# A change to a kernel

A Trainium2 kernel in Tile for eight cores. Each change is traced through the code before it is run; then its result is given, and at the end why.

## The inputs

From the reference program:

~~~python
kernel_name = 'mk_conv_preact_d2_conv_nchw512_f38dea'
~~~

The reference program's inputs, by name, type and shape, before any split over the cores:

~~~text
x: bfloat16 [8, 512, 32, 32]
L0_conv_Wq: bfloat16 [512, 512]
L0_conv_bq: bfloat16 [512]
L0_conv_Wk: bfloat16 [512, 512]
L0_conv_bk: bfloat16 [512]
L0_conv_Wv: bfloat16 [512, 512]
L0_conv_bv: bfloat16 [512]
L1_conv_weight: bfloat16 [512, 512, 3, 3]
L1_conv_bias: bfloat16 [512]
L1_conv_mask_weight: bfloat16 [512]
L1_conv_filter: bfloat16 [512, 1]
~~~

## The kernel

This version passes the check below.

~~~python
import concourse.bass as bass
import concourse.tile as tile
from concourse import mybir
from concourse.kernels.custom_comms.operand import get_peer_info
from concourse.libnrt import PhysicalAddress, logical_to_physical_core_id
F32 = mybir.dt.float32
BF16 = mybir.dt.bfloat16
ALU = mybir.AluOpType
ACT = mybir.ActivationFunctionType
AX = mybir.AxisListType
def input_shard_spec():
    return {
        "x": (("core_a", "core_b", "hbm"), None, None, None),
        "L1_conv_weight": ("hbm", ("core_a", "core_b"), None, None),
    }
def kernel(tc, ins, outs):
    nc = tc.nc
    out = outs[0]
    x = ins["x"]
    PE, DVE, SC, GP = nc.tensor, nc.vector, nc.scalar, nc.gpsimd
    with (
        tc.sbuf_pool(name="const", bufs=1) as cp,
        tc.sbuf_pool(name="big", bufs=1) as bp,
        tc.sbuf_pool(name="work", bufs=2) as wp,
                tc.psum_pool(name="ps_g", bufs=1) as ps_g,
    ):
        xb = bp.tile([128, 4, 1024], BF16, tag="xb", name="xb")
        xv = x.rearrange("o (t p) h w -> p (o t) (h w)", p=128)
        for ct in range(4):
            nc.sync.dma_start(out=xb[:, ct, :], in_=xv[:, ct, :])
        wnat = bp.tile([128, 3, 4, 512], BF16, tag="wnat", name="wnat")
        WI = {"Wk": 0, "Wq": 1, "Wv": 2}
        def load_w(n):
            nc.sync.dma_start(out=wnat[:, WI[n]], in_=ins["L0_conv_" + n].rearrange("(t p) i -> p t i", p=128))
        load_w("Wk")
        vecs = cp.tile([32, 128], BF16, name="vecs")
        GP.memset(vecs[:], 0.0)
        for i, n in enumerate(("L0_conv_bq", "L0_conv_bk", "L1_conv_bias", "L1_conv_mask_weight")):
            nc.scalar.dma_start(out=vecs[4 * i:4 * i + 4, :], in_=ins[n].rearrange("(t p) -> t p", p=128))
        nc.scalar.dma_start(out=vecs[16:20, :], in_=ins["L1_conv_filter"].rearrange("(t p) o -> t (p o)", p=128))
        load_w("Wq")
        load_w("Wv")
        bvb = cp.tile([128, 512], BF16, name="bvb")
        nc.sync.dma_start(out=bvb[:], in_=ins["L0_conv_bv"][:].partition_broadcast(128))
        wcn = bp.tile([128, 2, 128 * 9], BF16, tag="wcn", name="wcn")
        nc.sync.dma_start(out=wcn[:], in_=ins["L1_conv_weight"].rearrange("(t p) i a b -> p t (i a b)", p=128))
        ident = cp.tile([128, 128], BF16, name="ident")
        GP.memset(ident[:], 1.0)
        GP.affine_select(out=ident[:], in_=ident[:], compare_op=ALU.is_equal, fill=0.0, base=0,
                         pattern=[[-1, 128]], channel_multiplier=1)
        gm = cp.tile([128, 128], F32, name="gm")
        gmv = gm[:].rearrange("p (g i) -> p g i", i=16)
        GP.memset(gm[:], 1.0 / 16.0)
        GP.affine_select(out=gmv, in_=gmv, compare_op=ALU.is_ge, fill=0.0, base=0,
                         pattern=[[-16, 8], [0, 16]], channel_multiplier=1)
        GP.affine_select(out=gmv, in_=gmv, compare_op=ALU.is_ge, fill=0.0, base=15,
                         pattern=[[16, 8], [0, 16]], channel_multiplier=-1)
        nhalf = cp.tile([128, 4], F32, name="nhalf")
        GP.memset(nhalf[:], -0.5)
        V = bp.tile([128, 8, 8, 66], BF16, tag="V", name="V")
        GP.memset(V[:, :, :, 64:66], 1.0)
        ixi = cp.tile([128, 32], mybir.dt.int32, name="ixi")
        GP.iota(ixi[:], pattern=[[1, 32]], base=1, channel_multiplier=0)
        ix = cp.tile([128, 32], F32, name="ix")
        GP.tensor_copy(out=ix[:], in_=ixi[:])
        ixd = cp.tile([128, 2, 16], F32, name="ixd")
        GP.tensor_copy(out=ixd[:], in_=ix[:].rearrange("p (t q) -> p q t", q=2))
        W1 = cp.tile([128, 256], F32, name="W1")
        GP.tensor_copy(out=W1[:].rearrange("p (r w) -> p r w", w=32), in_=ix[:, None, :].to_broadcast([128, 8, 32]))
        W2 = cp.tile([128, 256], F32, name="W2")
        GP.tensor_copy(out=W2[:].rearrange("p (r w) -> p r w", w=32), in_=ix[:, 0:8, None].to_broadcast([128, 8, 32]))
        W3 = cp.tile([128, 4, 2], F32, name="W3")
        for k in range(4):
            GP.memset(W3[:, k, :], 1024.0 * k)
        me1 = cp.tile([128, 2, 4], F32, name="me1")
        acs = cp.tile([128, 2], F32, name="acs")
        x1 = bp.tile([128, 4, 1024], BF16, name="x1")
        scr = x1[:, 0, :]
        SC.activation(out=scr, in_=xb[:, 1, :], func=ACT.Identity, scale=1.0 / 1024.0, accum_out=me1[:, 0, 1:2])
        SC.activation(out=scr, in_=xb[:, 1, :], func=ACT.Square, scale=1.0 / 32.0, accum_out=me1[:, 1, 1:2])
        SC.activation(out=scr[:, 0:512], in_=xb[:, 3, 512:1024], func=ACT.Identity, scale=1.0 / 1024.0,
                      accum_out=acs[:, 0:1])
        SC.activation(out=scr[:, 0:512], in_=xb[:, 3, 512:1024], func=ACT.Square, scale=1.0 / 32.0,
                      accum_out=acs[:, 1:2])
        for ct in (0, 2):
            st = wp.tile([128, 2, 6], F32, tag="st1", name="st1")
            for h in range(2):
                DVE.bn_stats(out=st[:, h, :], in_=xb[:, ct, 512 * h:512 * h + 512])
            mv = wp.tile([128, 2], F32, tag="mv1", name="mv1")
            DVE.bn_aggr(out=mv[:], in_=st[:].rearrange("p a b -> p (a b)"))
            DVE.scalar_tensor_tensor(out=me1[:, 1, ct:ct + 1], in0=mv[:, 0:1], scalar=mv[:, 0:1], in1=mv[:, 1:2],
                                     op0=ALU.mult, op1=ALU.add)
            DVE.tensor_copy(out=me1[:, 0, ct:ct + 1], in_=mv[:, 0:1])
        st3 = wp.tile([128, 6], F32, tag="st3", bufs=1, name="st3")
        DVE.bn_stats(out=st3[:], in_=xb[:, 3, 0:512])
        mv3 = wp.tile([128, 2], F32, tag="mv3", bufs=1, name="mv3")
        DVE.bn_aggr(out=mv3[:], in_=st3[:])
        DVE.scalar_tensor_tensor(out=mv3[:, 1:2], in0=mv3[:, 0:1], scalar=mv3[:, 0:1], in1=mv3[:, 1:2],
                                 op0=ALU.mult, op1=ALU.add)
        DVE.scalar_tensor_tensor(out=me1[:, :, 3], in0=mv3[:], scalar=0.5, in1=acs[:], op0=ALU.mult, op1=ALU.add)
        gp1 = ps_g.tile([128, 2, 4], F32, tag="g", name="gp1")
        PE.matmul(gp1[:].rearrange("p a b -> p (a b)"), lhsT=gm[:], rhs=me1[:].rearrange("p a b -> p (a b)"),
                  start=True, stop=True)
        v1 = cp.tile([128, 4], F32, name="v1")
        DVE.tensor_copy(out=v1[:], in_=gp1[:, 0, :])
        DVE.tensor_tensor(out=v1[:], in0=v1[:], in1=gp1[:, 0, :], op=ALU.mult)
        DVE.tensor_tensor(out=v1[:], in0=gp1[:, 1, :], in1=v1[:], op=ALU.subtract)
        DVE.tensor_scalar(out=v1[:], in0=v1[:], scalar1=0.0, scalar2=1e-5, op0=ALU.max, op1=ALU.add)
        a1 = cp.tile([128, 4], F32, name="a1")
        GP.tensor_tensor(out=a1[:], in0=v1[:], in1=nhalf[:], op=ALU.pow)
        b1 = cp.tile([128, 4], F32, name="b1")
        DVE.scalar_tensor_tensor(out=b1[:], in0=gp1[:, 0, :], scalar=-1.0, in1=a1[:], op0=ALU.mult, op1=ALU.mult)
        tn = bp.tile([128, 4, 1024], BF16, tag="tn", name="tn")
        def norm1(hf):
            sl = slice(512 * hf, 512 * hf + 512)
            for ct in range(4):
                DVE.tensor_scalar(out=tn[:, ct, sl], in0=xb[:, ct, sl], scalar1=a1[:, ct:ct + 1],
                                  scalar2=b1[:, ct:ct + 1], op0=ALU.mult, op1=ALU.add)
        wTt = bp.tile([128, 3, 4, 512], BF16, tag="wT", name="wTt")
        wT = {n: wTt[:, i] for n, i in WI.items()}
        Kn = bp.tile([128, 4, 1024], BF16, tag="Kn", name="Kn")
        Ks = bp.tile([128, 4, 1024], BF16, tag="Ks", name="Ks")
        Q = bp.tile([128, 4, 1024], BF16, tag="Q", name="Q")
        Pt = bp.tile([128, 4, 1024], BF16, tag="Pt", name="Pt")
        rec = cp.tile([128, 4, 8, 2], F32, name="rec")
        wg = bp.tile([128, 8, 16 * 256], BF16, name="wg")
        Uloc = bp.tile([128, 4, 4, 256], BF16, tag="Ul", name="Uloc")
        wtmp = bp.tile([128, 8192], F32, tag="big32", name="wtmp")
        G = wtmp[:, 0:2304].rearrange("p (k o) -> p k o", o=256)
        with (
            tc.psum_pool(name="ps_s", bufs=2) as ps_s,
            tc.psum_pool(name="ps_m", bufs=1) as ps_m,
            tc.psum_pool(name="ps_o", bufs=2) as ps_o,
        ):
            turn = [0]
            def mt(shape, dt, name):
                turn[0] += 1
                if turn[0] % 2:
                    return ps_g.tile(shape, dt, tag="g", name=name)
                return ps_m.tile(shape, dt, tag="m", name=name)
            def transpose_w(n):
                for cp2 in range(2):
                    pt = ps_s.tile([128, 2, 1024], BF16, tag="s", name="pt")
                    for c in range(2):
                        ci = 2 * cp2 + c
                        for mo in range(4):
                            PE.transpose(pt[:, c, 128 * mo:128 * mo + 128], wnat[:, WI[n], mo, 128 * ci:128 * ci + 128],
                                         ident[:])
                    for c in range(2):
                        SC.copy(out=wT[n][:, 2 * cp2 + c, :], in_=pt[:, c, 0:512])
            def proj_chain(pm, n, mo, hf):
                for ci in range(4):
                    PE.matmul(pm, lhsT=wT[n][:, ci, 128 * mo:128 * mo + 128], rhs=tn[:, ci, 512 * hf:512 * hf + 512],
                              start=ci == 0, stop=ci == 3)
            def k_evac(pm, mo, hf):
                sl = slice(512 * hf, 512 * hf + 512)
                SC.activation(out=Kn[:, mo, sl], in_=pm, func=ACT.Identity, bias=bk[:, mo:mo + 1], scale=1.0)
                DVE.tensor_copy(out=Ks[64:128, mo, sl], in_=Kn[0:64, mo, sl])
                DVE.tensor_copy(out=Ks[0:64, mo, sl], in_=Kn[64:128, mo, sl])
            def q_evac(pm, mo, hf):
                DVE.tensor_scalar(out=Q[:, mo, 512 * hf:512 * hf + 512], in0=pm, scalar1=bq[:, mo:mo + 1], scalar2=None,
                                  op0=ALU.add)
            def k_proj2(hf, mp):
                pm = ps_s.tile([128, 2, 512], F32, tag="s", name="pmk")
                for i in range(2):
                    proj_chain(pm[:, i], "Wk", 2 * mp + i, hf)
                for i in range(2):
                    k_evac(pm[:, i], 2 * mp + i, hf)
            def k_proj(hf, mo):
                pm = mt([128, 512], F32, "pm")
                proj_chain(pm[:], "Wk", mo, hf)
                k_evac(pm[:], mo, hf)
            def q_proj(hf, mo):
                pm = mt([128, 512], F32, "pm")
                proj_chain(pm[:], "Wq", mo, hf)
                q_evac(pm[:], mo, hf)
            def v_proj(j):
                pm = mt([128, 512], F32, "pm")
                for ci in range(4):
                    PE.matmul(pm[:], lhsT=tn[:, ci, 128 * j:128 * j + 128], rhs=wT["Wv"][:, ci, :],
                              start=ci == 0, stop=ci == 3)
                DVE.tensor_tensor(out=V[:, j, :, 0:64], in0=pm[:].rearrange("p (h d) -> p h d", d=64),
                                  in1=bvb[:].rearrange("p (h d) -> p h d", d=64), op=ALU.add)
            wv = wcn[:].rearrange("p t (i k) -> p t i k", k=9)
            def conv_w_transpose(t0):
                if True:
                    n = min(4, 9 - t0)
                    pt = mt([128, 4, 256], BF16, "ptc")
                    for t in range(n):
                        for h in range(2):
                            PE.transpose(pt[:, t, 128 * h:128 * h + 128], wv[:, h, :, t0 + t], ident[:])
                    SC.activation(out=G[:, t0:t0 + n, :], in_=pt[:, 0:n, :], func=ACT.Copy, scale=0.25)
            def conv_w_transform():
                Gv = G.rearrange("p (y x) o -> p y x o", x=3)
                A = wtmp[:, 2304:5376].rearrange("p (a x o) -> p a x o", a=4, x=3)
                T = wtmp[:, 5376:6400].rearrange("p (a o) -> p a o", a=4)
                T3 = T[:, 0:3]
                GP.tensor_tensor(out=T3, in0=Gv[:, 0], in1=Gv[:, 2], op=ALU.add)
                GP.tensor_tensor(out=A[:, 1], in0=T3, in1=Gv[:, 1], op=ALU.add)
                GP.tensor_tensor(out=A[:, 2], in0=T3, in1=Gv[:, 1], op=ALU.subtract)
                GP.tensor_scalar(out=A[:, 0], in0=Gv[:, 0], scalar1=2.0, scalar2=1.0, op0=ALU.mult, op1=ALU.mult)
                GP.tensor_scalar(out=A[:, 3], in0=Gv[:, 2], scalar1=2.0, scalar2=1.0, op0=ALU.mult, op1=ALU.mult)
                GP.tensor_tensor(out=T, in0=A[:, :, 0], in1=A[:, :, 2], op=ALU.add)
                GP.tensor_tensor(out=Uloc[:, 1], in0=T, in1=A[:, :, 1], op=ALU.add)
                GP.tensor_tensor(out=Uloc[:, 2], in0=T, in1=A[:, :, 1], op=ALU.subtract)
                GP.tensor_scalar(out=Uloc[:, 0], in0=A[:, :, 0], scalar1=2.0, scalar2=1.0, op0=ALU.mult, op1=ALU.mult)
                GP.tensor_scalar(out=Uloc[:, 3], in0=A[:, :, 2], scalar1=2.0, scalar2=1.0, op0=ALU.mult, op1=ALU.mult)
                with tc.collective(replica_groups=[list(range(8))], shared_outs=[wg[:]], sems=1) as cc:
                    (recv,) = cc.sems
                    inc = cc.remote_dma_broadcast_einops(wg[:], Uloc[:].rearrange("p b a o -> p (b a o)"),
                                                         remote_sem=recv, repeat="R p f -> S p R f")
                    cc.wait_inc(recv, inc, acquire=[wg[:]])
            ots, stile = {}, {}
            def qk(u, t):
                ct, j = order[u]
                tk = slice(128 * j, 128 * j + 128)
                s = ps_s.tile([128, 2, 2, 2, 128], F32, tag="s", name="s")
                stile[u, t] = s
                for c in range(2):
                    for i in range(2):
                        for p in range(2):
                            rows = slice(64 * p, 64 * p + 64)
                            kk = Kn if i == p else Ks
                            PE.matmul(s[:, p, c, i, :], lhsT=kk[rows, 2 * t + c, tk], rhs=Q[rows, ct, tk],
                                      start=True, stop=True)
                SC.activation(out=Pt[:, (2 * u + t) % 4], in_=s[:].rearrange("p a b c d -> p (a b c d)"), func=ACT.Exp,
                              scale=0.125)
            def pv(u, t):
                ct, j = order[u]
                if u % 2 == 0 and t == 0:
                    ots[u // 2] = ps_o.tile([128, 260], F32, tag="o", name="ot")
                O = ots[u // 2][:, 130 * (u % 2):130 * (u % 2) + 130].rearrange("p (q d) -> p q d", d=65)
                P = Pt[:, (2 * u + t) % 4].rearrange("p (a b c d) -> p a b c d", a=2, b=2, c=2)
                for c in range(2):
                    for i in range(2):
                        for p in range(2):
                            first = t == 0 and c == 0 and i == 0 and p == 0
                            PE.matmul(O[:, p, :], lhsT=P[:, p, c, i, :], rhs=V[:, j, 4 * t + 2 * c + i, 0:65],
                                      start=first, stop=(t == 1 and c == 1 and i == 1), skip_group_check=True)
            ons = {}
            def pair_norm(k):
                ct, j = order[2 * k]
                O4 = ots[k][:].rearrange("p (q d) -> p q d", d=65)
                r = rec[:, ct, j:j + 2, :].rearrange("p a b -> p (a b)")
                DVE.reciprocal(out=r, in_=O4[:, :, 64])
                On = wp.tile([128, 4, 64], BF16, tag="On", name="On")
                DVE.tensor_tensor(out=On[:], in0=O4[:, :, 0:64], in1=r[:, :, None].to_broadcast([128, 4, 64]),
                                  op=ALU.mult)
                ons[k] = On
            def pair_back(k):
                ct, j = order[2 * k]
                pt = mt([128, 2, 128], BF16, "pto")
                for i in range(2):
                    PE.transpose(pt[:, i, :], ons[k][:].rearrange("p a b -> p (a b)")[:, 128 * i:128 * i + 128], ident[:])
                sl = slice(128 * j, 128 * j + 256)
                DVE.tensor_tensor(out=x1[:, ct, sl], in0=pt[:].rearrange("p a b -> p (a b)"), in1=xb[:, ct, sl],
                                  op=ALU.add)
                gn2_partial(ct, j // 2)
            st2, rc2 = {}, {}
            def gn2_partial(ct, k):
                if k == 0:
                    st2[ct] = wp.tile([128, 4, 6], F32, tag="st2", name="st2")
                    rc2[ct] = wp.tile([128, 256], F32, tag="rc2", name="rc2")
                xs = x1[:, ct, 256 * k:256 * k + 256]
                DVE.bn_stats(out=st2[ct][:, k, :], in_=xs)
                if k:
                    GP.tensor_tensor(out=rc2[ct][:], in0=rc2[ct][:] if k > 1 else x1[:, ct, 0:256], in1=xs, op=ALU.add)
            vp = ps_g.tile([128, 32], BF16, tag="g", name="vp")
            PE.transpose(vp[:, :], vecs[:, :], ident[0:32, 0:32])
            vec = cp.tile([128, 32], F32, name="vec")
            DVE.tensor_copy(out=vec[:], in_=vp[:])
            bq, bk, cb, mw, fl = (vec[:, 4 * i:4 * i + 4] for i in range(5))
            w2 = cp.tile([128, 4], F32, name="w2")
            GP.tensor_scalar(out=w2[:], in0=fl, scalar1=1.0, scalar2=2.0 / 31.0, op0=ALU.is_equal, op1=ALU.mult)
            GP.tensor_tensor(out=w2[:], in0=w2[:], in1=mw, op=ALU.mult)
            nw2 = cp.tile([128, 4], F32, name="nw2")
            GP.tensor_scalar(out=nw2[:], in0=w2[:], scalar1=-1.0, scalar2=None, op0=ALU.mult)
            transpose_w("Wk")
            transpose_w("Wq")
            norm1(0)
            k_proj2(0, 0)
            k_proj2(0, 1)
            q_proj(0, 0)
            transpose_w("Wv")
            v_proj(0)
            norm1(1)
            order = [(0, j) for j in range(4)] + [(1, j) for j in range(4)]
            order += [(0, j) for j in range(4, 8)] + [(1, j) for j in range(4, 8)]
            order += [(c, j) for c in (2, 3) for j in range(8)]
            fill = {
                0: [lambda: v_proj(1)], 1: [lambda: v_proj(2)], 2: [lambda: v_proj(3)], 3: [lambda: q_proj(0, 1)],
                4: [lambda: conv_w_transpose(0)], 5: [lambda: k_proj(1, 0)], 6: [lambda: conv_w_transpose(4)],
                7: [lambda: k_proj(1, 1)], 8: [lambda: conv_w_transpose(8), conv_w_transform],
                9: [lambda: k_proj(1, 2)], 11: [lambda: k_proj(1, 3)], 12: [lambda: q_proj(1, 0)],
                13: [lambda: v_proj(4)], 15: [lambda: v_proj(5)], 17: [lambda: v_proj(6)], 19: [lambda: v_proj(7)],
                21: [lambda: q_proj(1, 1)], 26: [lambda: q_proj(0, 2)], 32: [lambda: q_proj(1, 2)],
                40: [lambda: q_proj(0, 3)], 48: [lambda: q_proj(1, 3)],
            }
            Vw = None
            zr = None
            steps = {}
            for g, hs in ((0, (26, 28, 30, 32, 34, 36, 37)), (1, (35, 37, 39, 41, 43, 45, 46)),
                          (2, (51, 53, 55, 57, 59, 61, 62))):
                for h in hs:
                    steps.setdefault(h, []).append(g)
            def alloc_conv_in():
                nonlocal Vw, zr
                Vw = bp.tile([128, 4, 2, 16, 128], BF16, tag="big32", name="Vw")
                z = bp.tile([128, 6144], BF16, tag="wnat", name="zr")
                Z = z[:, 0:1152].rearrange("p (q r c) -> p q r c", q=2, c=18)
                R = z[:, 1152:3328].rearrange("p (b r c) -> p b r c", b=4, c=16)
                GP.memset(z[:, 0:3328], 0.0)
                y = z[:, 3328:4352].rearrange("p (q r c) -> p q r c", q=2, c=16)
                m = z[:, 4352:5376].rearrange("p (q r c) -> p q r c", q=2, c=16)
                zr = (Z, R, y, m)
            def gn2(ct):
                Z, R, y, m = zr
                last = ct == 3
                me = wp.tile([128, 2], F32, tag="me2", name="me2")
                DVE.bn_aggr(out=me[:], in_=st2[ct][:].rearrange("p a b -> p (a b)"))
                DVE.scalar_tensor_tensor(out=me[:, 1:2], in0=me[:, 0:1], scalar=me[:, 0:1], in1=me[:, 1:2],
                                         op0=ALU.mult, op1=ALU.add)
                yield
                gp = ps_g.tile([128, 2], F32, tag="g", name="gp2")
                PE.matmul(gp[:], lhsT=gm[:], rhs=me[:], start=True, stop=True)
                v = wp.tile([128, 1], F32, tag="v2", name="v2")
                DVE.tensor_scalar(out=v[:], in0=gp[:, 0:1], scalar1=gp[:, 0:1], scalar2=None, op0=ALU.mult)
                DVE.tensor_scalar(out=v[:], in0=v[:], scalar1=gp[:, 1:2], scalar2=0.0, op0=ALU.subtract, op1=ALU.min)
                DVE.tensor_scalar(out=v[:], in0=v[:], scalar1=-1.0, scalar2=1e-5, op0=ALU.mult, op1=ALU.add)
                a = wp.tile([128, 1], F32, tag="a2", name="a2")
                GP.tensor_tensor(out=a[:], in0=v[:], in1=nhalf[:, 0:1], op=ALU.pow)
                rc = rc2[ct]
                junk = wp.tile([128, 256], BF16, tag="junk", name="junk")
                mom = wp.tile([128, 4], F32, tag="mom", name="mom")
                DVE.scalar_tensor_tensor(out=junk[:], in0=rc[:], scalar=1.0, in1=W2[:], op0=ALU.mult, op1=ALU.mult,
                                         accum_out=mom[:, 0:1])
                DVE.scalar_tensor_tensor(out=junk[:], in0=rc[:], scalar=1.0, in1=W1[:], op0=ALU.mult, op1=ALU.mult,
                                         accum_out=mom[:, 1:2])
                DVE.scalar_tensor_tensor(out=junk[:, 0:8].rearrange("p (k e) -> p k e", e=2), in0=st2[ct][:, :, 1:5:3],
                                         scalar=1.0, in1=W3[:], op0=ALU.mult, op1=ALU.mult, accum_out=mom[:, 3:4])
                DVE.tensor_tensor(out=mom[:, 0:1], in0=mom[:, 0:1], in1=mom[:, 3:4], op=ALU.add)
                g169 = wp.tile([128, 1], F32, tag="g169", name="g169")
                DVE.tensor_scalar(out=g169[:], in0=gp[:, 0:1], scalar1=16896.0, scalar2=None, op0=ALU.mult)
                DVE.tensor_scalar(out=mom[:, 2:3], in0=me[:, 0:1], scalar1=gp[:, 0:1], scalar2=1024.0, op0=ALU.subtract,
                                  op1=ALU.mult)
                DVE.tensor_scalar(out=mom[:, 0:2], in0=mom[:, 0:2], scalar1=g169[:, 0:1], scalar2=None, op0=ALU.subtract)
                den = wp.tile([128, 1], F32, tag="den", name="den")
                DVE.tensor_scalar(out=den[:], in0=mom[:, 2:3], scalar1=a[:, 0:1], scalar2=1e-9, op0=ALU.mult, op1=ALU.max)
                DVE.reciprocal(out=den[:], in_=den[:])
                b = wp.tile([128, 1], F32, tag="b2", name="b2")
                DVE.scalar_tensor_tensor(out=b[:], in0=gp[:, 0:1], scalar=-1.0, in1=a[:], op0=ALU.mult, op1=ALU.mult)
                mu = wp.tile([128, 2], F32, tag="mu", name="mu")
                DVE.tensor_scalar(out=mu[:], in0=mom[:, 0:2], scalar1=a[:, 0:1], scalar2=den[:, 0:1], op0=ALU.mult,
                                  op1=ALU.mult)
                DVE.tensor_scalar(out=mu[:], in0=mu[:], scalar1=1.0, scalar2=32.0, op0=ALU.max, op1=ALU.min)
                DVE.tensor_scalar(out=mu[:], in0=mu[:], scalar1=12582912.0, scalar2=12582912.0, op0=ALU.add,
                                  op1=ALU.subtract)
                D = wp.tile([128, 2, 32], F32, tag="D", name="D")
                DVE.tensor_scalar(out=D[:, 0], in0=ix[:], scalar1=mu[:, 0:1], scalar2=None, op0=ALU.subtract)
                DVE.tensor_scalar(out=D[:, 1], in0=ixd[:].rearrange("p a b -> p (a b)"), scalar1=mu[:, 1:2], scalar2=None,
                                  op0=ALU.subtract)
                DVE.scalar_tensor_tensor(out=D[:], in0=D[:], scalar=-1.0, in1=D[:], op0=ALU.mult, op1=ALU.max)
                AB = wp.tile([128, 2, 32], BF16, tag="AB", name="AB")
                DVE.tensor_scalar(out=AB[:, 0], in0=D[:, 0], scalar1=nw2[:, ct:ct + 1], scalar2=1.0, op0=ALU.mult,
                                  op1=ALU.add)
                DVE.tensor_scalar(out=AB[:, 1], in0=D[:, 1], scalar1=w2[:, ct:ct + 1], scalar2=None, op0=ALU.mult)
                xv_ = x1[:, ct, :].rearrange("p (r t q) -> p q r t", q=2, t=16)
                if last:
                    SC.activation(out=y[:], in_=xv_, func=ACT.Identity, scale=a[:, 0:1], bias=b[:, 0:1])
                else:
                    GP.tensor_scalar(out=y[:], in0=xv_, scalar1=a[:, 0:1], scalar2=b[:, 0:1], op0=ALU.mult, op1=ALU.add)
                eng = DVE if last else GP
                yield
                ev, od = Z[:, 0], Z[:, 1]
                for r0, r1, hfs in (((0, 17, (0,)), (17, 32, (1,))) if last else ((0, 32, (0, 1)),)):
                    n = r1 - r0
                    eng.tensor_tensor(out=m[:, :, r0:r1],
                                      in0=AB[:, 0, r0:r1][:, None, :, None].to_broadcast([128, 2, n, 16]),
                                      in1=AB[:, 1].rearrange("p (q c) -> p q c", q=2)[:, :, None, :].to_broadcast([128, 2, n, 16]),
                                      op=ALU.subtract)
                    yy = y[:, :, r0:r1]
                    DVE.scalar_tensor_tensor(out=yy, in0=m[:, :, r0:r1], scalar=-1.0, in1=yy, op0=ALU.max, op1=ALU.mult)
                    DVE.tensor_scalar(out=Z[:, :, r0:r1, 1:17], in0=yy, scalar1=0.0, scalar2=None, op0=ALU.max)
                    yield
                    e, o = ev[:, r0:r1], od[:, r0:r1]
                    Rb = R[:, :, 1 + r0:1 + r1, :]
                    DVE.tensor_tensor(out=Rb[:, 0], in0=o[:, :, 0:16], in1=o[:, :, 1:17], op=ALU.subtract)
                    DVE.tensor_tensor(out=Rb[:, 1], in0=e[:, :, 1:17], in1=o[:, :, 1:17], op=ALU.add)
                    DVE.tensor_tensor(out=Rb[:, 2], in0=o[:, :, 1:17], in1=e[:, :, 1:17], op=ALU.subtract)
                    DVE.tensor_tensor(out=Rb[:, 3], in0=e[:, :, 1:17], in1=e[:, :, 2:18], op=ALU.subtract)
                    for hf in hfs:
                        yield
                        def rows(k):
                            return R[:, :, 16 * hf + k:16 * hf + k + 15:2, :]
                        vo = Vw[:, ct, hf].rearrange("p (b a) (r c) -> p a b r c", a=4, c=16)
                        DVE.tensor_tensor(out=vo[:, 0], in0=rows(0), in1=rows(2), op=ALU.subtract)
                        DVE.tensor_tensor(out=vo[:, 1], in0=rows(1), in1=rows(2), op=ALU.add)
                        DVE.tensor_tensor(out=vo[:, 2], in0=rows(2), in1=rows(1), op=ALU.subtract)
                        DVE.tensor_tensor(out=vo[:, 3], in0=rows(1), in1=rows(3), op=ALU.subtract)
                GP.tensor_scalar(out=x1[:, ct], in0=x1[:, ct], scalar1=1.0, scalar2=cb[:, ct:ct + 1], op0=ALU.mult, op1=ALU.add)
            with tc.manual_schedule(engines={mybir.EngineType.PE}):
                qk(0, 0)
                for h in range(64):
                    u, t = h // 2, h % 2
                    if h < 63:
                        qk((h + 1) // 2, (h + 1) % 2)
                    for f in fill.get(h, ()):
                        f()
                    pv(u, t)
                    if h == 22:
                        alloc_conv_in()
                        gens = [gn2(c) for c in range(4)]
                    if h % 4 == 3:
                        pair_norm(h // 4)
                    if h % 4 == 1 and h > 4:
                        pair_back(h // 4 - 1)
                    for g in steps.get(h, ()):
                        next(gens[g], None)
                pair_back(15)
        Mt = bp.tile([128, 2, 16, 128], BF16, tag="Kn", name="Mt")
        St = bp.tile([128, 4096], BF16, tag="Ks", name="St")
        wTt2 = bp.tile([128, 6144], BF16, tag="wT", name="ob")
        ob = wTt2[:, 0:4096].rearrange("p (t n) -> p t n", t=4)
        with tc.psum_pool(name="ps_c", bufs=7, reuse_waits="tile") as ps_c:
            pieces = [(mo, hf) for mo in range(4) for hf in range(2)]
            banks = {}
            def conv_mm(pc, b, cts):
                mo, hf = pieces[pc]
                if (pc, b) not in banks:
                    banks[pc, b] = ps_c.tile([128, 4, 128], F32, tag="c", name="pc")
                t = banks[pc, b]
                for ct in cts:
                    for a in range(4):
                        PE.matmul(t[:, a, :],
                                  lhsT=wg[:, 2 * ct + mo // 2, (4 * b + a) * 256 + 128 * (mo % 2):(4 * b + a) * 256 + 128 * (mo % 2) + 128],
                                  rhs=Vw[:, ct, hf, 4 * b + a, :], start=(ct == 0 and a == 0), stop=ct == 3,
                                  skip_group_check=True)
            def conv_evac(pc, b):
                SC.copy(out=Mt[:, pc % 2, 4 * b:4 * b + 4, :], in_=banks[pc, b][:])
            def conv_out(pc):
                mo, hf = pieces[pc]
                M = Mt[:, pc % 2].rearrange("p (b a) n -> p a b n", a=4)
                S = St[:, 0:1024].rearrange("p (d b n) -> p d b n", d=2, b=4)
                tt = St[:, 1024:1536].rearrange("p (b n) -> p b n", b=4)
                uu = St[:, 1536:2048].rearrange("p (b n) -> p b n", b=4)
                DVE.tensor_tensor(out=tt, in0=M[:, 1], in1=M[:, 2], op=ALU.add)
                DVE.tensor_tensor(out=S[:, 0], in0=tt, in1=M[:, 0], op=ALU.add)
                DVE.tensor_tensor(out=uu, in0=M[:, 1], in1=M[:, 2], op=ALU.subtract)
                DVE.tensor_tensor(out=S[:, 1], in0=uu, in1=M[:, 3], op=ALU.subtract)
                t2 = St[:, 2048:2304].rearrange("p (d n) -> p d n", d=2)
                u2 = St[:, 2304:2560].rearrange("p (d n) -> p d n", d=2)
                y2 = St[:, 2560:3072].rearrange("p (x d n) -> p x d n", x=2, d=2)
                DVE.tensor_tensor(out=t2, in0=S[:, :, 1], in1=S[:, :, 2], op=ALU.add)
                DVE.tensor_tensor(out=y2[:, 0], in0=t2, in1=S[:, :, 0], op=ALU.add)
                DVE.tensor_tensor(out=u2, in0=S[:, :, 1], in1=S[:, :, 2], op=ALU.subtract)
                DVE.tensor_tensor(out=y2[:, 1], in0=u2, in1=S[:, :, 3], op=ALU.subtract)
                sl = slice(512 * hf, 512 * hf + 512)
                for dx in range(2):
                    def img(t):
                        return t[:, mo, sl].rearrange("p (r d c x) -> p x d r c", d=2, c=16, x=2)[:, dx]
                    DVE.tensor_tensor(out=img(ob), in0=y2[:, dx].rearrange("p d (r c) -> p d r c", c=16), in1=img(x1),
                                      op=ALU.add)
            for _ in gens[3]:
                pass
            early = [(0, 0), (0, 1), (0, 2), (0, 3), (1, 0), (1, 1), (1, 2)]
            for pc, b in early:
                conv_mm(pc, b, (0, 1, 2))
            for pc in range(8):
                mo, hf = pieces[pc]
                for b in range(4):
                    conv_mm(pc, b, (3,) if (pc, b) in early else (0, 1, 2, 3))
                    conv_evac(pc, b)
                conv_out(pc)
            lands = [bp.tile([128, 4224 if tg == "V" else (6144 if tg == "wnat" else 4096)], BF16, tag=tg, name="land" + tg)
                     for tg in ("xb", "Q", "V", "Ul", "tn", "Pt", "wnat")]
            lands = [t[:, 0:4096].rearrange("p (r n) -> p r n", r=8) for t in lands]
            lw = bp.tile([128, 2, 1152], BF16, tag="wcn", name="landw")
            ov = out.rearrange("b (t p) h w -> p b t (h w)", p=128)
            parts = [(mo, 512 * hf, 512, lands[pc]) for pc, (mo, hf) in enumerate(pieces[:7])]
            parts += [(3, 512, 256, lw[:].rearrange("p a b -> p (a b)")[:, 0:2048].rearrange("p (r n) -> p r n", r=8)),
                      (3, 768, 256, wTt2[:, 4096:6144].rearrange("p (r n) -> p r n", r=8))]
            with tc.collective(replica_groups=[list(range(8))], shared_outs=[p[3] for p in parts], sems=len(parts)) as cc:
                for arm in tc.SwitchCoreId([mybir.EngineType.Pool, mybir.EngineType.SP]):
                    rank = arm.logical % 8
                    def peer(r):
                        phys = logical_to_physical_core_id(arm.logical - rank + r, arm.node_id_4)
                        return PhysicalAddress.from_phys(phys, node_id=arm.node_id_4)
                    if rank == 0:
                        cc.wait_entry_barrier(synchronizes=[p[3] for p in parts])
                        inc = sum(bin(get_peer_info(peer(r), arm.pa).peer_dma_mask).count("1") for r in range(1, 8))
                        for sem, (mo, c0, n, ld) in zip(cc.sems, parts):
                            cc.wait_inc(sem, inc, acquire=[ld[:, 1:8]])
                            nc.sync.dma_start(out=ov[:, 0, mo, c0:c0 + n], in_=ob[:, mo, c0:c0 + n])
                            nc.sync.dma_start(out=ov[:, 1:8, mo, c0:c0 + n], in_=ld[:, 1:8])
                    else:
                        info = get_peer_info(arm.pa, peer(0))
                        for sem, (mo, c0, n, ld) in zip(cc.sems, parts):
                            cc.remote_dma(ld[:, rank], ob[:, mo, c0:c0 + n], remote_sem=sem, pid=info.peer_pid,
                                          routing_id=info.peer_routing_id, dma_engine_mask=info.peer_dma_mask)
~~~

## The check

Each version is built for the chip and then run in the instruction-level simulator with its race detector on. The run must end, and the outputs must be finite and agree with the reference within bounds. A version can fail by a data race, a semaphore race, a deadlock, NaN or inf, wrong values, a read of memory that it has not written, or a refusal by the build. The simulator fills memory that was never written with NaN and refuses most reads of bytes that still belong to an earlier tile. Tile gives a tile its slot at its first write; tiles of one tag take their slots in the order in which the code first writes them, while other ready work may be reordered; a deadlock over slots is found when the kernel is built.

## Change 1, to the kernel above

~~~diff
--- before.py
+++ after.py
@@ -169,7 +169,10 @@
             def k_proj(hf, mo):
                 pm = mt([128, 512], F32, "pm")
                 proj_chain(pm[:], "Wk", mo, hf)
-                k_evac(pm[:], mo, hf)
+                sl = slice(512 * hf, 512 * hf + 512)
+                DVE.tensor_scalar(out=Kn[:, mo, sl], in0=pm[:], scalar1=bk[:, mo:mo + 1], scalar2=None, op0=ALU.add)
+                DVE.tensor_copy(out=Ks[64:128, mo, sl], in_=Kn[0:64, mo, sl])
+                DVE.tensor_copy(out=Ks[0:64, mo, sl], in_=Kn[64:128, mo, sl])
             def q_proj(hf, mo):
                 pm = mt([128, 512], F32, "pm")
                 proj_chain(pm[:], "Wq", mo, hf)
@@ -299,8 +302,8 @@
             Vw = None
             zr = None
             steps = {}
-            for g, hs in ((0, (26, 28, 30, 32, 34, 36, 37)), (1, (35, 37, 39, 41, 43, 45, 46)),
-                          (2, (51, 53, 55, 57, 59, 61, 62))):
+            for g, hs in ((0, (25, 26, 28, 29, 33, 34, 37, 38)), (1, (33, 36, 38, 41, 46, 47, 49, 50)),
+                          (2, (49, 51, 52, 53, 58, 59, 61, 62))):
                 for h in hs:
                     steps.setdefault(h, []).append(g)
             def alloc_conv_in():
@@ -323,12 +326,6 @@
                 yield
                 gp = ps_g.tile([128, 2], F32, tag="g", name="gp2")
                 PE.matmul(gp[:], lhsT=gm[:], rhs=me[:], start=True, stop=True)
-                v = wp.tile([128, 1], F32, tag="v2", name="v2")
-                DVE.tensor_scalar(out=v[:], in0=gp[:, 0:1], scalar1=gp[:, 0:1], scalar2=None, op0=ALU.mult)
-                DVE.tensor_scalar(out=v[:], in0=v[:], scalar1=gp[:, 1:2], scalar2=0.0, op0=ALU.subtract, op1=ALU.min)
-                DVE.tensor_scalar(out=v[:], in0=v[:], scalar1=-1.0, scalar2=1e-5, op0=ALU.mult, op1=ALU.add)
-                a = wp.tile([128, 1], F32, tag="a2", name="a2")
-                GP.tensor_tensor(out=a[:], in0=v[:], in1=nhalf[:, 0:1], op=ALU.pow)
                 rc = rc2[ct]
                 junk = wp.tile([128, 256], BF16, tag="junk", name="junk")
                 mom = wp.tile([128, 4], F32, tag="mom", name="mom")
@@ -338,17 +335,27 @@
                                          accum_out=mom[:, 1:2])
                 DVE.scalar_tensor_tensor(out=junk[:, 0:8].rearrange("p (k e) -> p k e", e=2), in0=st2[ct][:, :, 1:5:3],
                                          scalar=1.0, in1=W3[:], op0=ALU.mult, op1=ALU.mult, accum_out=mom[:, 3:4])
+                gs = wp.tile([128, 2], F32, tag="gs", name="gs")
+                DVE.tensor_copy(out=gs[:], in_=gp[:])
+                yield
+                v = wp.tile([128, 1], F32, tag="v2", name="v2")
+                DVE.tensor_scalar(out=v[:], in0=gs[:, 0:1], scalar1=gs[:, 0:1], scalar2=None, op0=ALU.mult)
+                DVE.tensor_scalar(out=v[:], in0=v[:], scalar1=gs[:, 1:2], scalar2=0.0, op0=ALU.subtract, op1=ALU.min)
+                DVE.tensor_scalar(out=v[:], in0=v[:], scalar1=-1.0, scalar2=1e-5, op0=ALU.mult, op1=ALU.add)
+                a = wp.tile([128, 1], F32, tag="a2", name="a2")
+                GP.tensor_tensor(out=a[:], in0=v[:], in1=nhalf[:, 0:1], op=ALU.pow)
                 DVE.tensor_tensor(out=mom[:, 0:1], in0=mom[:, 0:1], in1=mom[:, 3:4], op=ALU.add)
                 g169 = wp.tile([128, 1], F32, tag="g169", name="g169")
-                DVE.tensor_scalar(out=g169[:], in0=gp[:, 0:1], scalar1=16896.0, scalar2=None, op0=ALU.mult)
-                DVE.tensor_scalar(out=mom[:, 2:3], in0=me[:, 0:1], scalar1=gp[:, 0:1], scalar2=1024.0, op0=ALU.subtract,
+                DVE.tensor_scalar(out=g169[:], in0=gs[:, 0:1], scalar1=16896.0, scalar2=None, op0=ALU.mult)
+                DVE.tensor_scalar(out=mom[:, 2:3], in0=me[:, 0:1], scalar1=gs[:, 0:1], scalar2=1024.0, op0=ALU.subtract,
                                   op1=ALU.mult)
                 DVE.tensor_scalar(out=mom[:, 0:2], in0=mom[:, 0:2], scalar1=g169[:, 0:1], scalar2=None, op0=ALU.subtract)
+                yield
                 den = wp.tile([128, 1], F32, tag="den", name="den")
                 DVE.tensor_scalar(out=den[:], in0=mom[:, 2:3], scalar1=a[:, 0:1], scalar2=1e-9, op0=ALU.mult, op1=ALU.max)
                 DVE.reciprocal(out=den[:], in_=den[:])
                 b = wp.tile([128, 1], F32, tag="b2", name="b2")
-                DVE.scalar_tensor_tensor(out=b[:], in0=gp[:, 0:1], scalar=-1.0, in1=a[:], op0=ALU.mult, op1=ALU.mult)
+                DVE.scalar_tensor_tensor(out=b[:], in0=gs[:, 0:1], scalar=-1.0, in1=a[:], op0=ALU.mult, op1=ALU.mult)
                 mu = wp.tile([128, 2], F32, tag="mu", name="mu")
                 DVE.tensor_scalar(out=mu[:], in0=mom[:, 0:2], scalar1=a[:, 0:1], scalar2=den[:, 0:1], op0=ALU.mult,
                                   op1=ALU.mult)
@@ -370,7 +377,6 @@
                 else:
                     GP.tensor_scalar(out=y[:], in0=xv_, scalar1=a[:, 0:1], scalar2=b[:, 0:1], op0=ALU.mult, op1=ALU.add)
                 eng = DVE if last else GP
-                yield
                 ev, od = Z[:, 0], Z[:, 1]
                 for r0, r1, hfs in (((0, 17, (0,)), (17, 32, (1,))) if last else ((0, 32, (0, 1)),)):
                     n = r1 - r0
@@ -379,26 +385,34 @@
                                       in1=AB[:, 1].rearrange("p (q c) -> p q c", q=2)[:, :, None, :].to_broadcast([128, 2, n, 16]),
                                       op=ALU.subtract)
                     yy = y[:, :, r0:r1]
-                    DVE.scalar_tensor_tensor(out=yy, in0=m[:, :, r0:r1], scalar=-1.0, in1=yy, op0=ALU.max, op1=ALU.mult)
+                    if last:
+                        DVE.scalar_tensor_tensor(out=yy, in0=m[:, :, r0:r1], scalar=-1.0, in1=yy, op0=ALU.max, op1=ALU.mult)
+                    else:
+                        GP.tensor_scalar(out=m[:], in0=m[:], scalar1=1e30, scalar2=-1.0, op0=ALU.min, op1=ALU.max)
+                        yield
+                        DVE.tensor_tensor(out=yy, in0=m[:], in1=yy, op=ALU.mult)
                     DVE.tensor_scalar(out=Z[:, :, r0:r1, 1:17], in0=yy, scalar1=0.0, scalar2=None, op0=ALU.max)
-                    yield
                     e, o = ev[:, r0:r1], od[:, r0:r1]
                     Rb = R[:, :, 1 + r0:1 + r1, :]
-                    DVE.tensor_tensor(out=Rb[:, 0], in0=o[:, :, 0:16], in1=o[:, :, 1:17], op=ALU.subtract)
+                    eng.tensor_tensor(out=Rb[:, 0], in0=o[:, :, 0:16], in1=o[:, :, 1:17], op=ALU.subtract)
+                    eng.tensor_tensor(out=Rb[:, 3], in0=e[:, :, 1:17], in1=e[:, :, 2:18], op=ALU.subtract)
+                    if not last:
+                        yield
                     DVE.tensor_tensor(out=Rb[:, 1], in0=e[:, :, 1:17], in1=o[:, :, 1:17], op=ALU.add)
                     DVE.tensor_tensor(out=Rb[:, 2], in0=o[:, :, 1:17], in1=e[:, :, 1:17], op=ALU.subtract)
-                    DVE.tensor_tensor(out=Rb[:, 3], in0=e[:, :, 1:17], in1=e[:, :, 2:18], op=ALU.subtract)
                     for hf in hfs:
                         yield
+                        e2 = GP if hf == 1 and not last else DVE
                         def rows(k):
                             return R[:, :, 16 * hf + k:16 * hf + k + 15:2, :]
                         vo = Vw[:, ct, hf].rearrange("p (b a) (r c) -> p a b r c", a=4, c=16)
                         DVE.tensor_tensor(out=vo[:, 0], in0=rows(0), in1=rows(2), op=ALU.subtract)
                         DVE.tensor_tensor(out=vo[:, 1], in0=rows(1), in1=rows(2), op=ALU.add)
-                        DVE.tensor_tensor(out=vo[:, 2], in0=rows(2), in1=rows(1), op=ALU.subtract)
-                        DVE.tensor_tensor(out=vo[:, 3], in0=rows(1), in1=rows(3), op=ALU.subtract)
+                        e2.tensor_tensor(out=vo[:, 2], in0=rows(2), in1=rows(1), op=ALU.subtract)
+                        e2.tensor_tensor(out=vo[:, 3], in0=rows(1), in1=rows(3), op=ALU.subtract)
+                yield
                 GP.tensor_scalar(out=x1[:, ct], in0=x1[:, ct], scalar1=1.0, scalar2=cb[:, ct:ct + 1], op0=ALU.mult, op1=ALU.add)
-            with tc.manual_schedule(engines={mybir.EngineType.PE}):
+            with tc.manual_schedule(engines={mybir.EngineType.PE, mybir.EngineType.DVE}):
                 qk(0, 0)
                 for h in range(64):
                     u, t = h // 2, h % 2
@@ -460,8 +474,9 @@
                         return t[:, mo, sl].rearrange("p (r d c x) -> p x d r c", d=2, c=16, x=2)[:, dx]
                     DVE.tensor_tensor(out=img(ob), in0=y2[:, dx].rearrange("p d (r c) -> p d r c", c=16), in1=img(x1),
                                       op=ALU.add)
-            for _ in gens[3]:
-                pass
+            for g in (3, 0, 1, 2):
+                for _ in gens[g]:
+                    pass
             early = [(0, 0), (0, 1), (0, 2), (0, 3), (1, 0), (1, 1), (1, 2)]
             for pc, b in early:
                 conv_mm(pc, b, (0, 1, 2))
~~~

### Trace

1. The hunks in order.
 - `k_proj`: `k_evac` (ScalarE) becomes `DVE.tensor_scalar` from `pm` into `Kn`, followed by the two `Ks` copies.
 - `steps`: eight steps for each of generators 0, 1 and 2, at new half-steps.
 - `gn2`, statistics: new tile `gs` (tag "gs", [128,2] F32) copied from `gp` (PSUM tag "g"); `v`, `a`, `g169`, `mom[:,2:3]` and `b` now read `gs`; two new yields, and the one after `y` is gone.
 - `gn2`, body: for ct 0 to 2 a GpSimd min/max on `m`, a yield, then a DVE multiply; `Rb[:,0]` and `Rb[:,3]` go to `eng`, with a yield after them; `vo[:,2]` and `vo[:,3]` of hf 1 go to GpSimd; a yield precedes the `x1` bias add.
 - `manual_schedule` now also covers DVE.
 - The drain loop runs generators 3, 0, 1, 2.

2. `k_proj`. `pm` is one fp32 bank. The instruction has one PSUM tensor input, and its scalar `bk[:, mo:mo + 1]` is fp32 in SBUF from `vec`, written before the loop. The result is `pm + bk`, the value that `ACT.Identity` with scale 1.0 gave. Does a copy see an unwritten `Kn`? Both halves of `Kn[:, mo, sl]` are written just before. The Trainium skill says that the DVE drain does not make a same-engine read-after-write safe, so a semaphore is needed; these are tile accesses, for which Tile generates it. The last such call is at h=11. Tokens from 512 up are first used by `qk` of u=8, issued at h=15. Closed.

3. Step counts. For ct<3 the yields stand after the `me` update, after the `gs` copy, before `den`, after the GpSimd min/max, after `Rb[:,3]`, before hf 0, before hf 1, and before the `x1` add. That is eight yields and nine segments. Eight entries run segments 1 to 8, and the ninth, only the `x1` add, runs in the drain loop. `next(gens[g], None)` never skips work.

4. Does a generator start before its statistics are complete? `pair_back(k)` runs at h=4k+5, ahead of the steps of that h. Channel tile 0 ends with pair 5, at h=25: its first step is 25. Tile 1 ends with pair 7, h=33: first step 33. Tile 2 ends with pair 11, h=49: first step 49. Tile 3 ends with `pair_back(15)` after the loop. All four `bn_stats` and the last `rc2` add precede. `alloc_conv_in` runs at h=22, so `zr` exists at 25.

5. Z, R, y and m are slices of one tile shared by all generators. Does one overwrite another's data in program order? Generator 0 writes `y`,`m` at h=29 (segment 4), forms Z and R at 33 and 34, and reads R at 37 and 38. Generator 1 runs segments 1, 2, 3 at 33, 36, 38, none of which touches `zr`, and segment 4 at 41. Its last R read is at 50. Generator 2 writes `y`,`m` at 53 and ends R at 62. Generator 3 follows. The intervals are disjoint, and moves to GpSimd are tile accesses whose WAR and RAW edges Tile tracks.

6. Slots, with `bufs=2`. `me2`: generator 2 first writes at 49, and generator 0 last reads at 33. `gs`: generator 2 writes at 51, and generator 0 last reads at 29 (`b`). `mom`, `a2`, `den`, `b2`, `D`, `AB` end in segment 4, at 29, 41 and 53, so the third user always follows the first's end. `st2[2]` is first written at 37 by `pair_back(8)`; `st2[0]` is last read at 26. `st2[3]` is written at 53; `st2[1]` is last read at 36. `rc2[2]` is written at 41 and `rc2[3]` at 57; their predecessors are read at 26 and 36. No first write precedes the release it needs.

7. Can in-order DVE together with in-order PE lock? A cycle needs an instruction that waits on a later one. PSUM "g" has one slot: `gp2` needs the previous `g` tile evacuated, by instructions earlier in the text, and is itself freed by the `gs` copy in the same segment. At h=25 `pto` is consumed by the `x1` add before `gp2` at 26. The `ps_o` tile of pair k is first written at 4k, and pair k-2 was normalised at 4k-5. `On` of pair k, written at 4k+3, is released at 4k+5. The DVE copy to `gs` waits on the `gp2` matmul, which waits on `me` from the step before. GpSimd work feeding DVE (`a`, `m`, `y`, `rc`, `Rb`) depends only on earlier text. Vw's slot needs `wtmp` free: its readers are in `conv_w_transform`, h=8, against h=37. Every edge points backwards, so no cycle.

8. New GpSimd operands: `m`, `Z`, `R` and `Vw` are all SBUF, so the rule against PSUM is respected. `rows(k)` and `vo[:, 2]` have three free dims ([4, 8, 16]), like the `m` operation GpSimd already ran with [2, n, 16]. The largest row index, k=3 and hf=1, is 16+3+14=33, inside R's 34 rows. `o[:, :, 1:17]` starts 2 bytes off, element-aligned for bf16. Columns 0 and 17 of Z and rows 0 and 33 of R come from the memset and are never rewritten.

9. Values. `min(m,1e30)` then `max(...,-1)` leaves max(m,-1), since m is small; rounding back to bf16 is exact for a bf16 value. Multiplying by `yy` gives the old product. `gs` holds both columns of `gp`, in fp32. `mom` is completed in segment 3, before its use in segment 4.

10. The `x1` add. It is delayed beyond the loop. `y` has read x1 in segment 4, `rc2` earlier, and `conv_out` reads `img(x1)` later in the text. Each tile gets `cb` exactly once, since each generator has exactly one ninth segment. Closed.

11. Space. Big tiles: 201472 bytes. Constants: 5032, about 5152 with padding to 32 bytes. Work tiles before the change: 5304, about 5824 padded. That makes 212448. `gs` adds two padded slots, 64 bytes: 212512, against about 212,800. PSUM tags are unchanged. It fits, with about 300 bytes left.

12. No fault was found. The riskiest access is the shared `y`/`m` write of generator 1 at h=41; generator 0's last step at 38 closes it. The next risk is the DVE order, closed by every slot release preceding its claim. The forecast is a pass.

Verdict before the run: it passes the check (chance of passing: 86 in 100).

### Result

The version passed the check.

## Why change 1 passed

A near version deadlocked:

~~~text
concourse.bass_interp.DeadlockException: Deadlock detected!
Tile pto_1114 (needed by I-1115, InstMatmult from kernel.py::257) is waiting for a slot of tag 'g' of pool 'ps_g' (bufs=1); all of that tag's slots are held by gp2_1038.
Tile landxb_2702 (needed by I-2710, InstRemoteDMABroadcastHostgenTriggerAnt from kernel.py::495) is waiting for a slot of tag 'xb' of pool 'big' (bufs=1); all of that tag's slots are held by xb_106.
Tile landQ_2703 (needed by I-2710, InstRemoteDMABroadcastHostgenTriggerAnt from kernel.py::495) is waiting for a slot of tag 'Q' of pool 'big' (bufs=1); all of that tag's slots are held by Q_194.
[cut]
~~~

From that version to this one (the hunks that bear on the fault; one other is left out):

~~~diff
--- before.py
+++ after.py
@@ -336,8 +336,10 @@
                 DVE.scalar_tensor_tensor(out=junk[:, 0:8].rearrange("p (k e) -> p k e", e=2), in0=st2[ct][:, :, 1:5:3],
                                          scalar=1.0, in1=W3[:], op0=ALU.mult, op1=ALU.mult, accum_out=mom[:, 3:4])
+                gs = wp.tile([128, 2], F32, tag="gs", name="gs")
+                DVE.tensor_copy(out=gs[:], in_=gp[:])
                 yield
                 v = wp.tile([128, 1], F32, tag="v2", name="v2")
-                DVE.tensor_scalar(out=v[:], in0=gp[:, 0:1], scalar1=gp[:, 0:1], scalar2=None, op0=ALU.mult)
-                DVE.tensor_scalar(out=v[:], in0=v[:], scalar1=gp[:, 1:2], scalar2=0.0, op0=ALU.subtract, op1=ALU.min)
+                DVE.tensor_scalar(out=v[:], in0=gs[:, 0:1], scalar1=gs[:, 0:1], scalar2=None, op0=ALU.mult)
+                DVE.tensor_scalar(out=v[:], in0=v[:], scalar1=gs[:, 1:2], scalar2=0.0, op0=ALU.subtract, op1=ALU.min)
                 DVE.tensor_scalar(out=v[:], in0=v[:], scalar1=-1.0, scalar2=1e-5, op0=ALU.mult, op1=ALU.add)
                 a = wp.tile([128, 1], F32, tag="a2", name="a2")
@@ -354,5 +356,5 @@
                 DVE.reciprocal(out=den[:], in_=den[:])
                 b = wp.tile([128, 1], F32, tag="b2", name="b2")
-                DVE.scalar_tensor_tensor(out=b[:], in0=gp[:, 0:1], scalar=-1.0, in1=a[:], op0=ALU.mult, op1=ALU.mult)
+                DVE.scalar_tensor_tensor(out=b[:], in0=gs[:, 0:1], scalar=-1.0, in1=a[:], op0=ALU.mult, op1=ALU.mult)
                 mu = wp.tile([128, 2], F32, tag="mu", name="mu")
                 DVE.tensor_scalar(out=mu[:], in0=mom[:, 0:2], scalar1=a[:, 0:1], scalar2=den[:, 0:1], op0=ALU.mult,
~~~

The place most open to a lock is `gp2`, which holds the only slot of tag "g" in `ps_g`. `DVE.tensor_copy(out=gs[:], in_=gp[:])` stands in the same segment as the `gp2` matmul, so every read of `gp` ends before a later `mt` tile claims that slot.

In the near version `gp` is read until `in0=gp[:, 0:1]` in the instruction that forms `b`, two yields later. For generator 0 the matmul is at h=26 and `b` at h=29. `mt` alternates tags; counting its calls, the `pto` of `pair_back(6)` at h=29 is the 27th, so it takes "g". `pair_back` stands before the steps of that h. `manual_schedule` now holds DVE in text order as well, so the `x1` add that reads `pto` precedes `b`. `pto` waits for the slot, the slot for `b`, and `b` for the add behind `pto`. The message gives the first of these waits: `pto_1114` waits for a slot of tag 'g' held by `gp2_1038`. That these belong to generator 0 is likely; the message does not say. The waits of `landxb` and `landQ` are likely consequences.

The deciding rule comes from the code and the message: a slot is freed by its tile's last access, here a read, and with one slot (bufs=1) that reader must not stand behind the next claimant's own reader on an ordered engine.

On a chip. No chip run of this version is shown, and a pass in the simulator leaves that open.

The trace in hindsight. The forecast was right. Step 7 decided it: it named the single "g" slot and the `gs` copy "in the same segment" that frees it. The pass settles its doubt about ordered DVE beside ordered PE. It did not work out which `mt` calls land on "g" after h=26; counted, the next one is at h=29.

Step 1 is false in "`v`, `a`, `g169`, `mom[:,2:3]` and `b` now read `gs`": `a` reads `v` and `nhalf`. Step 6 is false in "generator 0 last reads at 33": `me` is last read in segment 3, at h=28. Step 10 is false in "each generator has exactly one ninth segment": generator 3 has six yields and so seven segments, and its `x1` add is in the seventh, still run once. None of these changes the finding. The byte totals of step 11 recount to 212512, with about 300 left.

To carry over. When a change spreads one PSUM tile's readers over several yields and also fixes an engine's order, find the next claimant of that tag's slot and check that the last reader stands ahead of the claimant's own consumer on that engine.
